# A change to a kernel

A Trainium2 kernel in raw Bass for eight cores. Each change is traced through the code before it is run; then its result is given, and at the end why.

## The inputs

From the reference program:

~~~python
kernel_name = 'mk_conv_preact_d1_conv_nchw384_be76ce'
_drawn_inputs = setup_inputs
def setup_inputs(seed: int = 0):
    np.random.seed(seed)
    _w = jnp.asarray
    def _rec_inputs():
        import jax
        import jax.numpy as jnp
        _gk = jax.random.key(seed)
        x = -4.65e-05 + 0.9999 * jax.random.normal(jax.random.fold_in(_gk, 1), (2, 384, 256, 256), jnp.float32)
        return x
    x = _rec_inputs()
    def _L0_conv_setup():
        import jax, jax.numpy as jnp
        import numpy as np
        B, DIM, H, W = (2, 384, 256, 256)
        HID = DIM * 1
        P = 8
        key = jax.random.key(seed)
        k0, k1, k2, k3, k4 = jax.random.split(key, 5)
        x = jax.random.normal(k0, (B, DIM, H, W), jnp.float32)
        fft_filter = jax.random.normal(k1, (HID, P, P // 2 + 1), jnp.float32)
        w_in = jax.random.normal(k2, (HID, DIM), jnp.float32) * (1.0 / np.sqrt(DIM))
        w_dw = jax.random.normal(k3, (HID, 1, 3, 3), jnp.float32) * (1.0 / 3.0)
        w_out = jax.random.normal(k4, (DIM, HID // 2), jnp.float32) * (1.0 / np.sqrt(HID // 2))
        return {'x': x, 'fft_filter': fft_filter, 'w_in': w_in, 'w_dw': w_dw, 'w_out': w_out}
    _L0_conv_all = _L0_conv_setup()
    _L0_conv_in = {k: v for k, v in _L0_conv_all.items() if k in ('fft_filter', 'w_in', 'w_dw', 'w_out', )}
    del _L0_conv_all
    return {
        "x": x,
        "L0_conv_fft_filter": _L0_conv_in["fft_filter"],
        "L0_conv_w_in": _L0_conv_in["w_in"],
        "L0_conv_w_dw": _L0_conv_in["w_dw"],
        "L0_conv_w_out": _L0_conv_in["w_out"],
    }
def setup_inputs(seed=0):
    import zlib
    import numpy as np
    out = dict(_drawn_inputs(seed))
    spreads = {}
    factors = {}
    for name, (base, spread) in spreads.items():
        noise = np.random.default_rng([zlib.crc32(name.encode()), seed]).standard_normal(out[name].shape)
        drawn = base * np.exp(spread * noise) if base else spread * noise
        out[name] = jnp.asarray(drawn.astype(out[name].dtype))
    for name, factor in factors.items():
        out[name] = (out[name] * factor).astype(out[name].dtype)
    return out
~~~

## The kernel

This version passes the check below. Parts that the changes do not touch are left out, as marked.

~~~python
from contextlib import ExitStack
import concourse.bass as bass
from concourse import mybir
F32 = mybir.dt.float32
F32R = mybir.dt.float32r
ALU = mybir.AluOpType
ACT = mybir.ActivationFunctionType
P = 128
EDGE = 8
NB, CH, H, W = 2, 384, 256, 256
CORES = 8
SIDE = H // 2
KT = CH // P
GROUPS = 32
CPG = CH // GROUPS
EPS = 1e-5
SR = 2 * EDGE
OWN = SIDE // SR
STRIPS = OWN + 1
TW = SIDE + 2
NPAIR = 4
PARTS = SIDE // (NPAIR * EDGE)
GROUPS_X = OWN * PARTS + 2
PC = NPAIR * EDGE
MOST = NPAIR + 1
UNIT = 2
XRING = 6
STRIP_PAIRS = PARTS * NPAIR
PAIRS = OWN * STRIP_PAIRS + 2 * NPAIR + 1
LAST_ROWS = 2
ROWS = SIDE + 1
UNITS = -(-PAIRS // UNIT)
AHEAD = 3
BXRING = AHEAD + 2
TFRING = 2 * NPAIR + 1
STASH = 24
KEPT = STASH - 2
PRE = STASH + AHEAD
LOW_BY_VECTOR = range(PRE, 2 * STRIP_PAIRS + NPAIR)
def rests_before(n):
    return n - len(range(LOW_BY_VECTOR.start, min(max(n, LOW_BY_VECTOR.start), LOW_BY_VECTOR.stop)))
F_BANKS, M_BANKS, O_BANKS = 3, 2, 3
EARLY = 16
BN = 512
CHUNK = 2048
LEFT = H * W - STASH * P
HEAD = LEFT % CHUNK
SIZES = [HEAD] + LEFT // CHUNK * [CHUNK]
NCHUNK = len(SIZES)
IN_PIECES = KT * NCHUNK - 2
RING = 6
SMALL_FROM, UNITS_FROM, SPLITS_AT = 2, 8, 8
ENTRIES = 1 + LEFT // BN
MERGED = 22
HID2 = CH // 2
LO = HID2 - P
def stash_unit_chunk(u):
    return UNITS_FROM + 3 * u // 2
def stash_pairs_at(n):
    return [p for p in range(STASH) if stash_unit_chunk(p // UNIT) + 1 + p % UNIT == n]
def entries_before(c):
    return 1 + sum(SIZES[:c]) // BN
def has_more(g):
    return g == GROUPS_X - 1
def pairs_of(g):
    first = g // PARTS * STRIP_PAIRS + g % PARTS * NPAIR
    return range(first, first + NPAIR + has_more(g)) if g < GROUPS_X else range(0)
def part_of(n):
    g = min(n // NPAIR, GROUPS_X - 1)
    return g, n - g * NPAIR
FIRST_COLS = 3 * PC // 2
WINDOWS = ([(0, 1, SR - 1, 0, FIRST_COLS), (0, 1, SR - 1, FIRST_COLS, SIDE - FIRST_COLS)]
           + [(S, 0, SR, 0, SIDE) for S in range(1, OWN - 1)]
           + [(OWN - 1, 0, SR // 2, 0, SIDE), (OWN - 1, SR // 2, SR // 2, 0, SIDE), (OWN, 0, LAST_ROWS, 0, SIDE)])
NW = len(WINDOWS)
TENSOR_WINDOWS = (NW - 3, NW - 2, NW - 1)
SUMMED_AFTER = {(NW - 3, 1): (NW - 3,), (NW - 3, PARTS - 1): (NW - 2, NW - 1)}
PRODUCT_LATER = {0: 1, **{w: 0 for w in range(1, NW - 3)}}
OUT_SLOTS = {1: (5, 6, 7, 8, 9, 10, 11, 12, 12, 13, 13, 14),
# ... lines 80 to 82 left out
def win_strip(w):
    return WINDOWS[w][0]
def win_first(w):
    return WINDOWS[w][1]
def win_rows(w):
    return WINDOWS[w][2]
def area(w):
    _, r0, nr, c0, nc = WINDOWS[w]
    return slice(r0, r0 + nr), slice(c0, c0 + nc)
def chunks(w):
    _, r0, nr, _, cols = WINDOWS[w]
    per = 512 // cols
    return [(max(r, r0), min(r + per, r0 + nr)) for r in range(r0 // per * per, r0 + nr, per)]
def out_products(w, p, i):
    if not 0 <= w < NW:
        return []
    every = [(m, n) for m in range(KT) for n in range(len(chunks(w)))]
    slots = OUT_SLOTS[w + 1]
    if len(every) != len(slots):
        slots = [slots[j * len(slots) // len(every)] for j in range(len(every))]
    return [job for job, slot in zip(every, slots) if slot == p * MOST + i]
def products_before(w):
    return sum(KT * len(chunks(v)) for v in range(w))
def there_before(w):
    def meet(v):
        return all(a.start < b.stop and b.start < a.stop for a, b in zip(area(v), area(w)))
    return max([v + 1 for v in range(w) if meet(v)], default=0)
def half_rows(w, h):
    mid = win_rows(w) // 2 if win_rows(w) > LAST_ROWS else 0
    return slice(0, mid) if h == 0 else slice(mid, win_rows(w))
def bank_jobs(S, p):
    g = S * PARTS + p
    inverses = [("t", S, p, k) for k in range(KT)] if g < GROUPS_X else []
    inverses += [("right", S)] if g < GROUPS_X and has_more(g) else []
    slots = [[] for _ in range(MOST)]
    few = len(pairs_of(g + 1)) < NPAIR
    for i, name in enumerate(inverses):
        slots[1 if few or S == 0 else min(i, 2)].append(name)
    for i in range(MOST):
        slots[i] += [("y", S - 1, m, c) for m, c in out_products(S - 1, p, i)]
    return slots
COLUMNS = {"t": 4 * 3, "right": 5, "y": 20}
PAIR_COLUMNS = 40
# ... lines 126 to 138 left out
def _bank_uses():
    use, n = {}, 0
    for S in range(NW + 1):
        for p in range(PARTS):
            names = sum(bank_jobs(S, p), [])
            for w in SUMMED_AFTER.get((S, p), ()):
                names += [("taps", w, c) for c in range(len(chunks(w)))]
            for name in names:
                use[name] = n
                n += 1
    return use
USE = _bank_uses()
DMA_TAPS = {2: ((0, 1), (0, -1)), 0: ((0, 1), (0, -1))}
DMA_WINDOWS = range(2, NW - 3)
SUM_IN = {2: 0, 0: 1}
TMPS = 2
LATE = range(1, NW - 3)
def dma_taps(tile, w):
    return DMA_TAPS.get(tile, ()) if w in DMA_WINDOWS else ()
def dma_before(w):
    return sum(v < w for v in DMA_WINDOWS)
def products_made(w, tile, i):
    return 4 * dma_before(w) + list(DMA_TAPS).index(tile) * 2 + i + 1
def vector_first(w):
    return 2 if 2 <= w < NW - 3 else 0
def vector_taps(tile, w):
    if tile == 1 and w in TENSOR_WINDOWS:
        return 0
    return (9 if tile == vector_first(w) else 8) - len(dma_taps(tile, w))
def centers_before(tile, w):
    return sum(tile != vector_first(v) and not (tile == 1 and v in TENSOR_WINDOWS) for v in range(w))
def taps_before(tile, w):
    return sum(vector_taps(tile, v) for v in range(w))
def conv_kernel(nc, x_head, x_all, x_px, x_own, w_in, w_out, w_dw, filt, dft, dft_t, select, group_mean, diag, out):
    with ExitStack() as ctx:
        def sb(name, shape, dt=F32):
            return ctx.enter_context(nc.sbuf_tensor(name, shape, dt))
        def sem(name):
            return ctx.enter_context(nc.semaphore(name))
        t_buf = sb("t_buf", [P, 2, KT, SR + 2, TW])
        with nc.sbuf_tensor("kept", [P, KEPT, 2, CH], F32R) as kept:
            pass
        acc = sb("acc", [P, KT, SR, SIDE])
        g1_hi = sb("g1_hi", [P, SR, SIDE], F32R)
        g1_lo = sb("g1_lo", [P, SR, SIDE], F32R)
        g2 = sb("g2", [P, SR, SIDE], F32R)
# ... lines 185 to 221 left out
        ps = ctx.enter_context(nc.psum_tensor("ps", [P, 8, 512], F32))
# ... lines 223 to 260 left out
        g_ready = sem("g_ready")
        g1_ready = sem("g1_ready")
        g2_ready = sem("g2_ready")
# ... lines 264 to 269 left out
        def wait(eng, s, value):
            if value > 0:
                eng.wait_ge(s, value)
        def hi_of(n):
            return kept[:, n, 0] if n < KEPT else bx_hi[:, n % BXRING]
        def lo_of(n):
            return kept[:, n, 1] if n < KEPT else bx_lo[:, n % BXRING]
        def t_whole(S):
            return (USE["t", S, PARTS - 1, KT - 1] if S < OWN else USE["right", S]) + 1
        def dw_ops(w, k):
            strip, r0, nr, c0, cols = WINDOWS[w]
            dst = acc[:, k, r0:r0 + nr, c0:c0 + cols]
            centers, by_dmas, others = [], [], []
            for di in (-1, 0, 1):
                for dj in (-1, 0, 1):
                    if k == 1 and w in TENSOR_WINDOWS:
                        continue
                    op = (dst, t_buf[:, strip % 2, k, r0 + 1 + di:r0 + 1 + di + nr, c0 + 1 + dj:c0 + 1 + dj + cols],
                          taps[:, k, (di + 1) * 3 + dj + 1:(di + 1) * 3 + dj + 2])
                    by_dma = (di, dj) in dma_taps(k, w)
                    (centers if (di, dj) == (0, 0) else by_dmas if by_dma else others).append(op)
            return centers, by_dmas, others
        def tap_diag(tap):
            return xt[:].rearrange("p u q c -> p (u q c)")[:, tap * P:(tap + 1) * P]
        def tmp_of(w, k, i):
            return tmp[:, SUM_IN[k] if i == 0 else 1 - SUM_IN[k], area(w)[0]]
        def gelu2(w):
            rows, cols = area(w)
            if w == 0:
                return tmp[P - LO:P, 0, rows, cols]
            return t_buf[P - LO:P, win_strip(w) % 2, 2, rows, 1 + cols.start:1 + cols.stop]
        def t_there(w):
            return USE["t", 0, 1, KT - 1] + 1 if w == 0 else t_whole(win_strip(w))
        y_last = xt[:, XRING - 1].rearrange("p q c -> p (q c)").rearrange("p (m r c) -> p m r c", m=KT, r=LAST_ROWS)
        def y_of(w, m):
            if w == NW - 1:
                return y_last[:, m]
            rows, cols = area(w)
            if w == NW - 2:
                return tmp[:, m // 2, SR // 2 * (m % 2):SR // 2 * (m % 2 + 1)]
            return y[:, m, rows, cols]
        def own(x, w, m):
            first, cols = win_strip(w) * SR - 1 + win_first(w), area(w)[1]
            return x[m, :, first:first + win_rows(w), cols]
        def bank(use):
            return ps[:, F_BANKS + M_BANKS + use % O_BANKS]
        def dft_bank(n):
            return ps[:, n % F_BANKS, 0:CH]
        def mix_bank(n):
            return ps[:, F_BANKS + n % M_BANKS, 0:CH]
        def t_bank(S, p, k):
            cols = PC if S < OWN else 2 * PC
            rows = SR if S < OWN else LAST_ROWS
            return bank(USE["t", S, p, k])[:, 0:rows * cols].rearrange("p (r c) -> p r c", c=cols)
        block = ctx.enter_context(nc.Block())
        @block.sync
        def _(sp):
# ... lines 327 to 334 left out
            def load(u):
                if u >= UNITS:
                    return
                if u >= XRING:
                    sp.wait_ge(b_done, (u - XRING + 1) * UNIT)
                pairs = min(UNIT, PAIRS - u * UNIT)
                sp.dma_start(xt[:, u % XRING, 0:pairs].rearrange("p q c -> p (q c)"), x_px[u, :, 0:pairs * CH]
                             ).then_inc(xt_in[u % XRING], 16)
            def store(w, m):
                if not 0 <= w < NW:
                    return
                if w >= NW - 2:
                    sp.wait_ge(emptied, USE["y", w, m, len(chunks(w)) - 1] + 1)
                elif w == NW - 3:
                    sp.wait_ge(late_res_in[m], 16)
                else:
                    sp.wait_ge(res_in[m], (w + 1) * 16)
                sp.dma_start(own(out, w, m), y_of(w, m)).then_inc(stored[m] if w < NW - 3 else late_stored, 16)
            def load_late_x():
                sp.wait_ge(gelu_ready, (NW - 3) * 2)
                sp.wait_ge(b_done, PAIRS)
                for w in (NW - 2, NW - 1):
                    for m in range(KT):
                        sp.dma_start(y_of(w, m), own(x_own, w, m)).then_inc(late_x_in, 16)
            for n in range(KT * NCHUNK):
                at = 2 * (n - SMALL_FROM)
                for dst, src in small[max(at, 0):max(at + 2, 0)]:
                    sp.dma_start(dst, src).then_inc(set_in, 16)
                for u in range(STASH // UNIT):
                    if n == stash_unit_chunk(u):
# ... lines 365 to 403 left out
        def _(pool):
            nc.gpsimd.memset(wo2_lo[0:P - LO].bitcast(F32), 0.0).then_inc(wo2_padded, 1)
            pool.wait_ge(stat_ready, KT)
            nc.gpsimd.memset(t_buf[:, :, :, :, 0:TW:TW - 1], 0.0).then_inc(zeroed, 1)
            nc.gpsimd.memset(t_buf[:, 0, :, 1, 1:TW - 1], 0.0).then_inc(zeroed, 1)
            nc.gpsimd.memset(pool_s[:], 0.0).then_inc(pool_step, 1)
            def add_x(w, m):
                if not 0 <= w < NW - 2:
                    return
                pool.wait_ge(emptied, USE["y", w, m, len(chunks(w)) - 1] + 1)
                pool.dma_start(y_of(w, m), own(x_own, w, m), accum_op=ALU.add
                               ).then_inc(res_in[m] if w < NW - 3 else late_res_in[m], 16)
            fences = [0]
            def fence():
                fences[0] += 1
                pool.wait_ge(pool_step, fences[0])
                nc.gpsimd.tensor_tensor(pool_s[:, 1:2], pool_s[:, 0:1], pool_s[:, 0:1], ALU.add).then_inc(pool_step, 1)
            def add_pair(w, k):
                if not dma_taps(k, w):
                    return
                pool.wait_ge(tmp_ready, products_made(w, k, 1))
                fence()
                pool.dma_start(tmp_of(w, k, 0), tmp_of(w, k, 1), accum_op=ALU.add).then_inc(pair_in[k], 16)
            def add_taps(w, k):
                if not dma_taps(k, w):
                    return
                pool.wait_ge(tap[k], taps_before(k, w + 1))
                pool.wait_ge(pair_in[k], dma_before(w + 1) * 16)
                fence()
                pool.dma_start(acc[:, k, *area(w)], tmp_of(w, k, 0), accum_op=ALU.add).then_inc(tap_in[k], 16)
            for S in range(NW + 1):
                add_pair(S, 2)
# ... lines 436 to 442 left out
        def _(pe):
            pe.wait_ge(set_in, 176)
            nc.tensor.matmul(ps[:, 7, 0:CH], sel_s, filt_s, start=True, stop=True).then_inc(filter_made, 1)
            def group_sum(n, bank):
                pe.wait_ge(gs, (1, 6)[n])
                nc.tensor.matmul(ps[:, bank, 0:1], gmean_s, gst[:, (0, 3)[n]:(1, 4)[n]],
                                 start=True, stop=True).then_inc(gp, 1)
            def mean_share(bank):
                pe.wait_ge(gs, 13)
                for k in range(KT):
                    for c in range(KT):
                        mm = nc.tensor.matmul(ps[:, bank, k:k + 1], wi[:, c, k * P:(k + 1) * P], gst[:, 11:12],
                                              start=(c == 0), stop=(c == KT - 1))
                mm.then_inc(gp, 1)
            def forward(n):
                if n >= PAIRS:
                    return
                u, q = divmod(n, UNIT)
                if q == 0:
                    pe.wait_ge(xt_in[u % XRING], (u // XRING + 1) * 16)
                wait(pe, lo_ready, n - F_BANKS + 1)
                for k in range(KT):
                    mm = nc.tensor.matmul(dft_bank(n)[:, k * P:(k + 1) * P],
                                          xt[:, u % XRING, q, k * P:(k + 1) * P], dft_s[:],
                                          start=(k == 0), stop=(k == KT - 1))
                mm.then_inc(b_done, 1)
            def rest(n):
                if n >= PAIRS or n in LOW_BY_VECTOR:
                    return
                if n == 0:
                    pe.wait_ge(diag_ready, 1)
                pe.wait_ge(bx_ready, n + 1)
                if n < STASH:
                    pe.wait_ge(ac_done, n + 1)
                nc.tensor.matmul(dft_bank(n), minus_one[:], hi_of(n), start=False, stop=True,
                                 skip_group_check=True).then_inc(rest_done, 1)
            def mix(n):
                pe.wait_ge(lo_ready, n + 1)
                wait(pe, tf_ready, n - M_BANKS + 1)
                for k in range(KT):
                    hi = hi_of(n)[:, k * P:(k + 1) * P]
                    lo = lo_of(n)[:, k * P:(k + 1) * P]
                    if n == 0:
                        pe.wait_ge(wi_split, 2 * (k + 1))
                    nc.tensor.matmul(mix_bank(n), hi, wi_hi[:, k], start=(k == 0), stop=False)
                    nc.tensor.matmul(mix_bank(n), hi, wi_lo[:, k], start=False, stop=False)
                    mm = nc.tensor.matmul(mix_bank(n), lo, wi_hi[:, k], start=False, stop=(k == KT - 1))
                mm.then_inc(a_done, 1)
            def through_mixing(n):
                if n + AHEAD >= PRE:
                    forward(n + AHEAD)
                mix(n)
                if n + AHEAD - 1 >= PRE:
                    rest(n + AHEAD - 1)
            by_patch = dftt_s[:].rearrange("f (a r c) -> f a r c", a=2, c=EDGE)
            def inverse(S, p, k):
# ... lines 499 to 518 left out
            def inverse_right(S):
                use = USE["right", S]
                pairs = pairs_of(GROUPS_X - 1)
                wait(pe, emptied, use - O_BANKS + 1)
                px = dftt_s[:].rearrange("f (r c) -> f r c", c=EDGE)[:, EDGE - 2:EDGE + LAST_ROWS, 0]
                for k in range(KT):
                    mm = nc.tensor.matmul(bank(use)[:, k * SR:k * SR + px.shape[1]],
                                          tf[:, pairs[NPAIR] % TFRING, k * P:(k + 1) * P], px,
                                          start=True, stop=True)
                mm.then_inc(d_done, 1)
            def outward(w, m, n):
                if (m, n) == (0, 0):
                    pe.wait_ge(g1_ready, (w + 1) * 2)
                    pe.wait_ge(g2_ready, (w + 1) * 2)
                use = USE["y", w, m, n]
                wait(pe, emptied, use - O_BANKS + 1)
                r0, r1 = chunks(w)[n]
                cols = area(w)[1]
                c = cols.stop - cols.start
                o = bank(use)[:, 0:(r1 - r0) * c].rearrange("p (r c) -> p r c", c=c)
                mw = slice(m * P, (m + 1) * P)
                nc.tensor.matmul(o, wo1_hi[:, mw], g1_hi[:, r0:r1, cols], start=True, stop=False)
                nc.tensor.matmul(o, wo1_lo[:, mw], g1_hi[:, r0:r1, cols], start=False, stop=False)
                nc.tensor.matmul(o, wo1_hi[:, mw], g1_lo[:, r0:r1, cols], start=False, stop=False)
                nc.tensor.matmul(o, wo2_hi[:, mw], g2[:, r0:r1, cols], start=False, stop=False)
                nc.tensor.matmul(o, wo2_lo[:, mw], g2[:, r0:r1, cols],
                                 start=False, stop=True).then_inc(w_done, 1)
            def bank_job(name, *which):
                {"t": inverse, "right": inverse_right, "y": outward}[name](*which)
            def sum_taps(w):
                pe.wait_ge(diag_made, 9)
                pe.wait_ge(emptied, t_there(w))
                pe.wait_ge(halo_ready, win_strip(w) * KT)
                for n, (r0, r1) in enumerate(chunks(w)):
                    use = USE["taps", w, n]
                    wait(pe, emptied, use - O_BANKS + 1)
                    o = bank(use)[:, 0:(r1 - r0) * SIDE].rearrange("p (r c) -> p r c", c=SIDE)
                    for tap in range(9):
                        di, dj = tap // 3, tap % 3
                        mm = nc.tensor.matmul(o, tap_diag(tap),
                                              t_buf[:, win_strip(w) % 2, 1, r0 + di:r1 + di, dj:dj + SIDE],
                                              start=(tap == 0), stop=(tap == 8))
                    mm.then_inc(summed, 1)
            for n in range(PRE):
                forward(n)
                rest(n)
            for n in range(2):
                group_sum(n, 4 + n)
            for n in pairs_of(0):
                through_mixing(n)
            mean_share(6)
            pe.wait_ge(wo_split, 4)
            pe.wait_ge(wo2_padded, 1)
            for S in range(NW + 1):
                for p in range(PARTS):
                    pairs = pairs_of(S * PARTS + p + 1)
                    for i, jobs in enumerate(bank_jobs(S, p)):
                        if i < len(pairs):
                            through_mixing(pairs[i])
                        for job in jobs:
                            bank_job(*job)
                    for w in SUMMED_AFTER.get((S, p), ()):
                        sum_taps(w)
        @block.scalar
        def _(act):
            def evacuate_forward(n):
                if n >= PAIRS:
                    return
                act.wait_ge(b_done, n + 1)
                if n < STASH:
                    first = dft_bank(n).rearrange("p (k a f) -> p k a f", k=KT, a=2)[:, :, :, 0]
                    nc.scalar.activation(dcs[:, :, n], first, ACT.Identity)
                if n - BXRING >= KEPT:
                    act.wait_ge(a_done, n - BXRING + 1)
                nc.scalar.activation(hi_of(n), dft_bank(n), ACT.Identity).then_inc(bx_ready, 1)
            def evacuate_rest(n):
                if n >= PAIRS or n in LOW_BY_VECTOR:
                    return
                act.wait_ge(rest_done, rests_before(n) + 1)
                if n == LOW_BY_VECTOR.stop:
                    act.wait_ge(lo_ready, n)
                nc.scalar.activation(lo_of(n), dft_bank(n), ACT.Identity).then_inc(lo_ready, 1)
            def buffer_free(S, k):
                if S >= 2:
                    w = S - 1
                    act.wait_ge(tap[k], taps_before(k, w + 1))
                    if k == 2:
                        act.wait_ge(g_ready, w * 2 + 1)
            def evacuate_inverse(S, p, k):
                done = KT * (S * PARTS + p)
                rows, cols = (LAST_ROWS, 2 * PC) if S == OWN else (SR, PC)
                act.wait_ge(d_done, done + k + 1)
                if p == 0:
                    buffer_free(S, k)
                nc.scalar.activation(t_buf[:, S % 2, k, 2:2 + rows, 1 + p * cols:1 + (p + 1) * cols],
                                     t_bank(S, p, k), ACT.Identity, bias=beta[:, k:k + 1]).then_inc(emptied, 1)
            def evacuate_right(S):
                act.wait_ge(d_done, KT * GROUPS_X + 1)
                rows = 2 + LAST_ROWS
                for k in range(KT):
                    last = nc.scalar.activation(t_buf[:, S % 2, k, 0:rows, TW - 1],
                                                bank(USE["right", S])[:, k * SR:k * SR + rows],
                                                ACT.Identity, bias=beta[:, k:k + 1])
                last.then_inc(emptied, 1)
            def evacuate_out(w, m, n):
# ... lines 624 to 630 left out
                r0, r1 = chunks(w)[n]
                dst = y_of(w, m)[:, r0 - win_first(w):r1 - win_first(w)]
                c = dst.shape[2]
                nc.scalar.activation(dst, bank(USE["y", w, m, n])[:, 0:(r1 - r0) * c
                                                                  ].rearrange("p (r c) -> p r c", c=c),
                                     ACT.Identity).then_inc(emptied, 1)
            def evacuate(name, *which):
                {"t": evacuate_inverse, "right": evacuate_right, "y": evacuate_out}[name](*which)
            def halo(S, k):
                if not 1 <= S < STRIPS:
                    return
                act.wait_ge(emptied, t_whole(S - 1))
                buffer_free(S, k)
                nc.scalar.activation(t_buf[:, S % 2, k, 0:2, 0:TW - 1], t_buf[:, (S - 1) % 2, k, SR:SR + 2, 0:TW - 1],
                                     ACT.Identity).then_inc(halo_ready, 1)
            def make_diag():
                act.wait_ge(b_done, PAIRS)
                for n in range(9):
                    nc.scalar.activation(tap_diag(n), minus_one[:].bitcast(F32), ACT.Copy,
                                         scale=taps[:, 1, n:n + 1]).then_inc(diag_made, 1)
            def evacuate_taps(w, n):
                act.wait_ge(summed, sum(len(chunks(v)) for v in TENSOR_WINDOWS if v < w) + n + 1)
                if n == 0:
                    act.wait_ge(g1_ready, there_before(w) * 2)
                r0, r1 = chunks(w)[n]
                sums = bank(USE["taps", w, n])[:, 0:(r1 - r0) * SIDE].rearrange("p (r c) -> p r c", c=SIDE)
                nc.scalar.activation(acc[:, 1, r0:r1], sums, ACT.Copy, scale=-1.0).then_inc(emptied, 1)
            def center(w, k, h):
                if not 0 <= w < NW:
                    return
                if h == 0:
                    act.wait_ge(emptied, t_there(w))
                    wait(act, halo_ready, win_strip(w) * KT)
                    wait(act, (g_ready, g1_ready, g2_ready)[k], there_before(w) * 2)
                    if w == 0:
                        act.wait_ge(a_done, acc_free)
                dst, src, weight = dw_ops(w, k)[0][0]
                rows = half_rows(w, h)
                if rows.stop > rows.start:
                    ins = nc.scalar.activation(dst[:, rows], src[:, rows], ACT.Copy, scale=weight)
                if h == 1:
                    ins.then_inc(center_ready[k], 1)
            def product(w, k, i, h):
                if not dma_taps(k, w):
                    return
                if h == 0:
# ... lines 677 to 682 left out
                    else:
                        act.wait_ge((pair_in if i == 0 else tap_in)[2], dma_before(w + 1) * 16)
                _, src, weight = dw_ops(w, k)[1][i]
                rows = half_rows(w, h)
                ins = nc.scalar.activation(tmp_of(w, k, i)[:, rows], src[:, rows], ACT.Copy, scale=weight)
                if h == 1:
                    ins.then_inc(tmp_ready, 1)
            def gelu(w, k, h):
                if not 0 <= w < NW:
                    return
                if h == 0:
                    if dma_taps(k, w):
                        act.wait_ge(tap_in[k], dma_before(w + 1) * 16)
                    else:
                        act.wait_ge(tap[k], taps_before(k, w + 1))
                src = (acc[:, 0] if k == 0 else acc[0:LO, 2])[:, *area(w)]
                dst = src if k == 0 else gelu2(w)
                rows = half_rows(w, h)
                if rows.stop > rows.start:
                    ins = nc.scalar.activation(dst[:, rows], src[:, rows], ACT.Gelu)
                if h == 1:
                    ins.then_inc(gelu_ready, 1)
            def leading_part(w, k, h):
                if not 0 <= w < NW:
                    return
                if h == 0:
                    act.wait_ge(g_ready, w * 2 + (2 if k == 1 else 1))
                    wait(act, w_done, products_before(there_before(w)))
                    if w == 0:
                        act.wait_ge(a_done, g_free)
                half = slice(0, P) if k == 1 else slice(P - LO, P)
                rows = slice(win_first(w) + half_rows(w, h).start, win_first(w) + half_rows(w, h).stop)
                at = half, rows, area(w)[1]
                if rows.stop > rows.start:
                    ins = nc.scalar.activation((g1_hi if k == 1 else g2)[at], acc[:, k][at], ACT.Identity)
                if h == 1:
                    ins.then_inc(g1_ready if k == 1 else g2_ready, 1)
            for n in range(PRE):
                evacuate_forward(n)
                evacuate_rest(n)
            act.wait_ge(gs, 7)
            nc.scalar.activation(gst[:, 5:6], gst[:, 4:5], ACT.Sqrt).then_inc(ga, 1)
            act.wait_ge(zeroed, 2)
            act.wait_ge(beta_ready, 1)
            for S in range(NW + 1):
                w = S
                def halves(task, *which):
                    return [lambda h=h: task(*which, h) for h in range(2)]
                def whole(task, *which):
                    return [lambda: task(*which)]
                l1, l2 = halves(leading_part, w - 1, 1), halves(leading_part, w, 2)
                c0, c1, c2 = (halves(center, w, k) for k in range(KT))
                if w in TENSOR_WINDOWS:
                    c1 = [lambda n=n, w=w: evacuate_taps(w, n) for n in range(len(chunks(w)))]
                m = [halves(product, w, k, i) for k in DMA_TAPS for i in range(2)]
                g0, g2nd = halves(gelu, w, 0), halves(gelu, w, 2)
                h0, h1, h2 = (whole(halo, S, k) for k in range(KT))
                if w == 0:
                    between = (
                        MOST * ([],),
                        ([], [], c2[:1], c2[1:], []),
                        (c1[:1], c1[1:], [], [], []),
                        ([], [], g2nd[:1], g2nd[1:], []),
                    )
                elif w == NW:
                    between = (MOST * ([],),) * PARTS
                elif w == NW - 3:
# ... lines 750 to 786 left out
                for p in range(PARTS):
                    pairs = pairs_of(S * PARTS + p + 1)
                    for i in range(MOST):
                        if i < len(pairs) and pairs[i] + AHEAD >= PRE:
                            evacuate_forward(pairs[i] + AHEAD)
                        for task in between[p][i]:
                            task()
                        if i < len(pairs) and pairs[i] + AHEAD - 1 >= PRE:
                            evacuate_rest(pairs[i] + AHEAD - 1)
                        for job in bank_jobs(S, p)[i]:
                            evacuate(*job)
        @block.vector
        def _(dve):
            def split_weights():
                dve.wait_ge(set_in, 176)
                nc.vector.tensor_copy(minus_one[:], diag_s).then_inc(diag_ready, 1)
                for k, hi in enumerate((wo1_hi, wo2_hi)):
                    nc.vector.tensor_copy(hi[:], wo_raw[:, k]).then_inc(wo_split, 1)
                dve.wait_ge(wo_split, 2)
                for k, (hi, lo) in enumerate(((wo1_hi, wo1_lo), (wo2_hi, wo2_lo))):
                    rows = slice(P - LO if k else 0, P)
                    nc.vector.tensor_tensor(lo[rows], wo_raw[rows, k], hi[rows].bitcast(F32),
                                            ALU.subtract).then_inc(wo_split, 1)
                dve.wait_ge(filter_made, 1)
                nc.vector.tensor_copy(fil[:], ps[:, 7, 0:CH]).then_inc(fil_ready, 1)
            def kept_statistics(n):
                dve.wait_ge(bx_ready, n + 1)
                both = dft_bank(n).rearrange("p (k a f) -> p k a f", k=KT, a=2)
                for k in range(KT):
                    ins = nc.vector.bn_stats(ac_st[:, k, n * 6:(n + 1) * 6], both[:, k, :, 1:])
                ins.then_inc(ac_done, 1)
            made = [0]
            def few_link(ins):
                made[0] += 1
                ins.then_inc(few_made, 1)
                dve.wait_ge(few_made, made[0])
            def kept_entry(k):
# ... lines 824 to 826 left out
                few_link(nc.vector.bn_aggr(few_mv[:, 2:4], few_st))
                few_link(nc.vector.tensor_tensor(few[10], few[0], few[0], ALU.mult))
                few_link(nc.vector.tensor_tensor(few[11], few[10], few[1], ALU.add))
                few_link(nc.vector.tensor_scalar(few[12], few[3], float(STASH), None, ALU.mult))
                few_link(nc.vector.tensor_scalar(few[13], few[11], STASH * (P - 2) / 2, None, ALU.mult))
                for half in range(2):
                    at = 3 * half
                    few_link(nc.vector.memset(bnst[:, at:at + 1], STASH * P / 2))
                    few_link(nc.vector.tensor_scalar(bnst[:, at + 1:at + 2], few[2], 1 / EDGE, None, ALU.mult))
                    few_link(nc.vector.tensor_tensor(bnst[:, at + 2:at + 3], few[12], few[13], ALU.add))
            last = entries_before(MERGED) - 1
            aggregated = bnst[:, last * 6:]
            for n in range(KT * NCHUNK):
# ... lines 840 to 847 left out
                for i in range(SIZES[c] // BN):
                    if n >= IN_PIECES:
                        dve.wait_ge(piece_in[n - IN_PIECES][i], 16)
                    at = (entries_before(c) + i) * 6
                    ins = nc.vector.bn_stats(bnst[:, at:at + 6],
                                             ring[:, n % RING, i * BN:(i + 1) * BN])
                ins.then_inc(chunk_used, 1)
                for pair in stash_pairs_at(n):
                    kept_statistics(pair)
                if k == KT - 1 and c == MERGED - 1:
# ... lines 858 to 861 left out
                    for half in range(2):
                        at = 3 * half
                        nc.vector.memset(aggregated[:, at:at + 1], seen / 2).then_inc(merged, 1)
                        nc.vector.tensor_copy(aggregated[:, at + 1:at + 2], mv[:, k, 0:1]).then_inc(merged, 1)
                        nc.vector.tensor_scalar(aggregated[:, at + 2:at + 3], mv[:, k, 1:2], seen / 2, None,
                                                ALU.mult).then_inc(merged, 1)
                if c == NCHUNK - 1:
                    if k == 0:
# ... lines 870 to 876 left out
            def link(ins):
                done[0] += 1
                ins.then_inc(gs, 1)
                dve.wait_ge(gs, done[0])
            v = [gst[:, n:n + 1] for n in range(12)]
            link(nc.vector.tensor_reduce(v[0], mv[:, :, 0], mybir.AxisListType.X, ALU.add))
            dve.wait_ge(gp, 1)
            link(nc.vector.tensor_scalar(v[9], ps[:, 4, 0:1], -1.0, None, ALU.mult))
            link(nc.vector.tensor_scalar(off[:, 0], mv[:, :, 0], v[9], None, ALU.add))
            link(nc.vector.tensor_tensor(off[:, 1], off[:, 0], off[:, 0], ALU.mult))
            link(nc.vector.tensor_tensor(off[:, 2], off[:, 1], mv[:, :, 1], ALU.add))
            link(nc.vector.tensor_reduce(v[3], off[:, 2], mybir.AxisListType.X, ALU.add))
# ... lines 889 to 891 left out
            link(nc.vector.reciprocal(v[6], v[5]))
            link(nc.vector.tensor_tensor(v[7], v[6], v[6], ALU.mult))
            link(nc.vector.tensor_tensor(v[8], v[7], v[4], ALU.mult))
            link(nc.vector.tensor_scalar(v[7], v[8], -0.5, 1.5, ALU.mult, ALU.add))
            link(nc.vector.tensor_tensor(v[10], v[6], v[7], ALU.mult))
            for k in range(KT):
                nc.vector.tensor_scalar(wi_hi[:, k], wi[:, k], v[10], None, ALU.mult).then_inc(wi_split, 1)
                dve.wait_ge(wi_split, 2 * k + 1)
                nc.vector.scalar_tensor_tensor(wi_lo[:, k], wi[:, k], v[10], wi_hi[:, k].bitcast(F32),
                                               ALU.mult, ALU.subtract).then_inc(wi_split, 1)
            link(nc.vector.tensor_tensor(v[11], v[9], v[10], ALU.mult))
            dve.wait_ge(zeroed, 2)
            dve.wait_ge(fil_ready, 1)
            def filtered(n):
                dve.wait_ge(a_done, n + 1)
                if n >= TFRING:
                    g = part_of(n - TFRING)[0]
                    dve.wait_ge(d_done, (g + 1) * KT + has_more(g))
                nc.vector.tensor_tensor(tf[:, n % TFRING], mix_bank(n), fil[:], ALU.mult).then_inc(tf_ready, 1)
                low_part(n + AHEAD)
            def low_part(n):
                if n not in LOW_BY_VECTOR:
                    return
                dve.wait_ge(bx_ready, n + 1)
                if n == LOW_BY_VECTOR.start:
                    dve.wait_ge(lo_ready, n)
                wait(dve, a_done, n - BXRING + 1)
                nc.vector.tensor_tensor(bx_lo[:, n % BXRING], dft_bank(n), bx_hi[:, n % BXRING].bitcast(F32),
                                        ALU.subtract).then_inc(lo_ready, 1)
            def window(w):
                def first(k, op):
                    dst, src, weight = op
                    dve.wait_ge(emptied, t_there(w))
                    wait(dve, halo_ready, win_strip(w) * KT)
                    wait(dve, g_ready if k == 0 else g2_ready, there_before(w) * 2)
                    if w == 0:
                        dve.wait_ge(a_done, acc_free)
                    nc.vector.tensor_scalar(dst, src, weight, None, ALU.mult).then_inc(tap[k], 1)
                def other(k, n, op):
                    dst, src, weight = op
                    if n == 0 and k != vector_first(w):
                        dve.wait_ge(center_ready[k], centers_before(k, w + 1))
                    wait(dve, tap[k], taps_before(k, w) + n)
                    nc.vector.scalar_tensor_tensor(dst, src, weight, dst, ALU.mult, ALU.add).then_inc(tap[k], 1)
                def product(k):
                    dve.wait_ge(gelu_ready, w * 2 + (2 if k == 0 else 1))
                    if k == 0:
                        if w in TENSOR_WINDOWS:
                            dve.wait_ge(emptied, USE["taps", w, len(chunks(w)) - 1] + 1)
                        else:
                            dve.wait_ge(tap[1], taps_before(1, w + 1))
                        a = acc[:, 1, *area(w)]
                        nc.vector.tensor_tensor(a, a, acc[:, 0, *area(w)], ALU.mult).then_inc(g_ready, 1)
                    else:
                        a = acc[P - LO:P, 2, *area(w)]
                        nc.vector.tensor_tensor(a, a, gelu2(w), ALU.mult).then_inc(g_ready, 1)
                todo = []
                for k in range(KT):
                    centers, _, others = dw_ops(w, k)
                    steps = [lambda k=k, o=centers[0]: first(k, o)] if k == vector_first(w) else []
                    n0 = len(steps)
                    steps += [lambda k=k, n=n, o=o, n0=n0: other(k, n + n0, o) for n, o in enumerate(others)]
                    todo.append(steps)
                a, b, c = todo
                if w >= NW - 3:
                    return c, a, [lambda: product(2), lambda: product(0)]
                if w >= 2:
                    return c + a + b[:4], b[4:], [lambda: product(2), lambda: product(0)]
                ops = a[:-2]
                for n in range(2):
                    ops += a[len(a) - 2 + n:len(a) - 1 + n] + c[n:n + 1]
                c = c[2:]
                ops += c[:-3]
                for n in range(3):
                    ops += c[len(c) - 3 + n:][:1] + b[n:n + 1]
                b = b[3:]
                return ops, b, [lambda: product(2), lambda: product(0)]
            def rest_of_g(w, k):
                dve.wait_ge(g1_ready if k == 1 else g2_ready, w * 2 + 1)
                wait(dve, w_done, products_before(there_before(w)))
                if k == 1:
                    nc.vector.tensor_tensor(g1_lo[:, *area(w)], acc[:, 1, *area(w)],
                                            g1_hi[:, *area(w)].bitcast(F32), ALU.subtract).then_inc(g1_ready, 1)
                else:
                    nc.vector.tensor_tensor(g2[0:LO, *area(w)], acc[P - LO:P, 2, *area(w)],
                                            g2[P - LO:P, *area(w)].bitcast(F32), ALU.subtract).then_inc(g2_ready, 1)
            def plus_x(w, i):
                m, n = divmod(i, len(chunks(w)))
                use = USE["y", w, m, n]
                if i == 0:
                    dve.wait_ge(late_x_in, 2 * KT * 16)
                dve.wait_ge(emptied, use)
                dve.wait_ge(w_done, products_before(w) + i + 1)
                r0, r1 = chunks(w)[n]
                y_rows = y_of(w, m)[:, r0 - win_first(w):r1 - win_first(w)]
                nc.vector.tensor_tensor(y_rows, bank(use)[:, 0:(r1 - r0) * SIDE].rearrange("p (r c) -> p r c", c=SIDE),
                                        y_rows, ALU.add).then_inc(emptied, 1)
            for n in pairs_of(0):
                filtered(n)
            dve.wait_ge(gp, 3)
            nc.vector.tensor_tensor(beta[:], ps[:, 6, 0:KT], taps[:, :, 9], ALU.mult).then_inc(beta_ready, 1)
            for S in range(NW + 1):
                w = S
                ops = []
                if w < NW - 3:
                    most, b, products = window(w)
                    ops = most + products[:1] + b + products[1:]
                rests = [lambda w=w, k=k: rest_of_g(w - 1, k) for k in (2, 1)]
                if w == NW - 3:
                    c, a, half = window(w)
                    own_rests = [lambda w=w, k=k: rest_of_g(w, k) for k in (2, 1)]
                    ops = c[:2] + rests[1:] + c[2:] + a[:3] + half[:1] + a[3:] + own_rests[:1]
                elif w == NW - 2:
# ... lines 1005 to 1025 left out
                if w in PRODUCT_LATER:
                    late = ops.pop()
                at = 0
                for p in range(PARTS):
                    pairs = pairs_of(S * PARTS + p + 1)
                    for i in range(len(pairs) + 1):
# ... lines 1032 to 1035 left out
                        elif S == OWN:
                            done = min(part * 0.45, 1) if p == 0 else 1
                        until = max(at, int(len(ops) * done + 1e-6))
                        for op in ops[at:until]:
                            op()
                        at = until
                        if i < len(pairs):
                            filtered(pairs[i])
# ... lines 1044 to 1075 left out
def kernel(x, L0_conv_fft_filter, L0_conv_w_in, L0_conv_w_dw, L0_conv_w_out):
# ... lines 1077 to 1087 left out
    for b in range(NB):
        for c in range(CORES // NB):
# ... lines 1090 to 1093 left out
            for q in range(STASH):
                S, at = divmod(q, STRIP_PAIRS)
                outside[S * SR:(S + 1) * SR, at * EDGE:(at + 1) * EDGE] = False
            left = mine[inner][:, outside].reshape(KT, P, LEFT)
            n = SIDE // EDGE + 1
            patches = mine[inner, :n * EDGE, :n * EDGE].reshape(CH, n, EDGE, n, EDGE).transpose(1, 3, 2, 4, 0)
            patches = patches.reshape(n, n, EDGE * EDGE, CH)
            px = np.zeros((UNITS, P, UNIT, CH), np.float32)
            for g in range(GROUPS_X):
                S, p = g // PARTS, g % PARTS
                for q in range(NPAIR + has_more(g)):
# ... lines 1105 to 1108 left out
                    else:
                        pair = patches[n - 1, 2 * (p * NPAIR + q):2 * (p * NPAIR + q) + 2]
                    u, at = divmod(pairs_of(g)[q], UNIT)
                    px[u, :pair.shape[0] * EDGE * EDGE, at] = pair.reshape(-1, CH)
            maps.append({
                "x_head": np.ascontiguousarray(left[:, :, :HEAD]),
                "x_all": np.ascontiguousarray(left[:, :, HEAD:].reshape(KT, P, LEFT // CHUNK, CHUNK).transpose(0, 2, 1, 3)),
                "x_px": px.reshape(UNITS, P, UNIT * CH),
                "x_own": np.ascontiguousarray(mine[:, :ROWS, :SIDE].reshape(KT, P, ROWS, SIDE)),
                "w_dw": np.ascontiguousarray(np.concatenate([taps.reshape(CH, 9), filt[:, 0, 0:1]], axis=1)),
                "filt": np.ascontiguousarray(filt.reshape(CH, -1).T),
# ... lines 1120 to 1124 left out
    args = [nc.dram_tensor(f"in_{n}", maps[0][n].shape, mybir.dt.from_np(maps[0][n].dtype),
                           kind="ExternalInput").ap() for n in names]
    out = nc.dram_tensor("out", (KT, P, ROWS, SIDE), F32, kind="ExternalOutput").ap()
# ... lines 1128 to 1140 left out
~~~

## The check

Each version is built for the chip and then run in the instruction-level simulator with its race detector on. The run must end, and the outputs must be finite and agree with the reference within bounds. A version can fail by a data race, a semaphore race, a deadlock, NaN or inf, wrong values, a read of memory that it has not written, or a refusal by the build. The simulator fills memory that was never written with NaN and refuses most reads of bytes that still belong to an earlier tile.

## Change 1, to the kernel above

~~~diff
--- before.py
+++ after.py
@@ -561,7 +561,9 @@
                     mm.then_inc(summed, 1)
             for n in range(PRE):
                 forward(n)
-                rest(n)
+                if n:
+                    rest(n - 1)
+            rest(PRE - 1)
             for n in range(2):
                 group_sum(n, 4 + n)
             for n in pairs_of(0):
@@ -719,7 +721,9 @@
                     ins.then_inc(g1_ready if k == 1 else g2_ready, 1)
             for n in range(PRE):
                 evacuate_forward(n)
-                evacuate_rest(n)
+                if n:
+                    evacuate_rest(n - 1)
+            evacuate_rest(PRE - 1)
             act.wait_ge(gs, 7)
             nc.scalar.activation(gst[:, 5:6], gst[:, 4:5], ACT.Sqrt).then_inc(ga, 1)
             act.wait_ge(zeroed, 2)
@@ -918,9 +922,12 @@
                 wait(dve, a_done, n - BXRING + 1)
                 nc.vector.tensor_tensor(bx_lo[:, n % BXRING], dft_bank(n), bx_hi[:, n % BXRING].bitcast(F32),
                                         ALU.subtract).then_inc(lo_ready, 1)
+            def owned(w, at):
+                return at[:, :, 0:SIDE - 1] if 3 <= w < NW - 1 else at
             def window(w):
                 def first(k, op):
                     dst, src, weight = op
+                    dst, src = owned(w, dst), owned(w, src)
                     dve.wait_ge(emptied, t_there(w))
                     wait(dve, halo_ready, win_strip(w) * KT)
                     wait(dve, g_ready if k == 0 else g2_ready, there_before(w) * 2)
@@ -929,6 +936,7 @@
                     nc.vector.tensor_scalar(dst, src, weight, None, ALU.mult).then_inc(tap[k], 1)
                 def other(k, n, op):
                     dst, src, weight = op
+                    dst, src = owned(w, dst), owned(w, src)
                     if n == 0 and k != vector_first(w):
                         dve.wait_ge(center_ready[k], centers_before(k, w + 1))
                     wait(dve, tap[k], taps_before(k, w) + n)
@@ -940,11 +948,11 @@
                             dve.wait_ge(emptied, USE["taps", w, len(chunks(w)) - 1] + 1)
                         else:
                             dve.wait_ge(tap[1], taps_before(1, w + 1))
-                        a = acc[:, 1, *area(w)]
-                        nc.vector.tensor_tensor(a, a, acc[:, 0, *area(w)], ALU.mult).then_inc(g_ready, 1)
+                        a = owned(w, acc[:, 1, *area(w)])
+                        nc.vector.tensor_tensor(a, a, owned(w, acc[:, 0, *area(w)]), ALU.mult).then_inc(g_ready, 1)
                     else:
-                        a = acc[P - LO:P, 2, *area(w)]
-                        nc.vector.tensor_tensor(a, a, gelu2(w), ALU.mult).then_inc(g_ready, 1)
+                        a = owned(w, acc[P - LO:P, 2, *area(w)])
+                        nc.vector.tensor_tensor(a, a, owned(w, gelu2(w)), ALU.mult).then_inc(g_ready, 1)
                 todo = []
                 for k in range(KT):
                     centers, _, others = dw_ops(w, k)
@@ -970,11 +978,11 @@
                 dve.wait_ge(g1_ready if k == 1 else g2_ready, w * 2 + 1)
                 wait(dve, w_done, products_before(there_before(w)))
                 if k == 1:
-                    nc.vector.tensor_tensor(g1_lo[:, *area(w)], acc[:, 1, *area(w)],
-                                            g1_hi[:, *area(w)].bitcast(F32), ALU.subtract).then_inc(g1_ready, 1)
+                    lo, whole, hi = (owned(w, at[:, *area(w)]) for at in (g1_lo, acc[:, 1], g1_hi))
+                    nc.vector.tensor_tensor(lo, whole, hi.bitcast(F32), ALU.subtract).then_inc(g1_ready, 1)
                 else:
-                    nc.vector.tensor_tensor(g2[0:LO, *area(w)], acc[P - LO:P, 2, *area(w)],
-                                            g2[P - LO:P, *area(w)].bitcast(F32), ALU.subtract).then_inc(g2_ready, 1)
+                    lo, whole, hi = (owned(w, at[:, *area(w)]) for at in (g2[0:LO], acc[P - LO:P, 2], g2[P - LO:P]))
+                    nc.vector.tensor_tensor(lo, whole, hi.bitcast(F32), ALU.subtract).then_inc(g2_ready, 1)
             def plus_x(w, i):
                 m, n = divmod(i, len(chunks(w)))
                 use = USE["y", w, m, n]
~~~

### Trace

1. The diff, hunk by hunk.
   - PE prologue: `rest(n)` becomes `rest(n - 1)`, with a trailing `rest(PRE - 1)`. It touches banks 0 to 2, `rest_done`, `b_done`.
   - ACT prologue: the same shift of `evacuate_rest`. It touches `bx_ready`, `lo_ready`.
   - New helper `owned`, cutting to `0:SIDE - 1` when `3 <= w < NW - 1`; used in `first`.
   - `other`: the same cut of `dst`, `src`.
   - `product`: the same cut of `acc` tiles 0, 1, 2 and of `gelu2(w)`.
   - `rest_of_g`: the same cut of `g1_lo`, `g1_hi`, `g2`, `acc`.

2. Constants. `OWN` = 128/16 = 8, `PARTS` = 4, `PRE` = 27, `LOW_BY_VECTOR` = 27..35. `WINDOWS` has 2 + 6 + 3 entries, so `NW` = 11. `owned` cuts windows 3 to 9. Windows 0, 1, 2 and 10 stay whole.

3. Does the shifted prologue deadlock? PE now issues f0, f1, r0, f2, r1, f3, r2, up to f26, r25, r26. ACT issues ef0, ef1, er0, ef2, er1, up to ef26, er25, er26.
   - First trips: r0 waits `diag_ready`, `bx_ready` 1 and `ac_done` 1. ef0 needs only f0, and the statistics need only `bx_ready` 1. er0 waits `rest_done` 1. f3 waits `lo_ready` 1, from er0, which stands before ef3 on ACT.
   - Middle trip, n = 12: f12 waits `lo_ready` 10 (er9). ACT reaches er9 just after ef10, which needs f10, already issued. r11 waits `bx_ready` 12 from ef11; ef11 follows er9, and er9 needs r9, issued before f11.
   - Last: f26 waits `lo_ready` 24 (er23). er23 follows ef24; r23 follows f24, which waits `lo_ready` 22. No cycle appears.

4. Can the statistics loop on DVE, the loads on sync and the new order close a loop? `kept_statistics(23)` waits `bx_ready` 24, hence f23, hence er20, none of which needs f24. Only r23 now stands behind f24, which needs unit 12. `load(12)` waits `b_done` >= (12 - 6 + 1) * 2 = 14, long reached. The lines that issue it are left out, but f24 had to run in this prologue before the change too. In the printed lines the DVE stream does not wait for `lo_ready` 24 before finishing its chunks; `kept_entry` is partly left out. Nothing circular is visible.

5. Is a dft bank overwritten or read across engines? f(n) takes bank n % 3 after `lo_ready` n - 2, so pair n - 3 has been drained twice, and its statistics preceded its rest. While DVE reads bank n, ACT has finished ef(n) (`bx_ready`) and er(n) cannot start until r(n), which waits `ac_done`. ACT and PE then use other banks. The Trainium skill's PSUM page puts the collision at one bank and quadrant, and the accesses are separated by bank.

6. Does r(n - 1) with `start=False` after f(n) still accumulate? The PSUM page says a first matmul clears the bits of its own 2 KiB bank only. f(n) lies in another bank, so the bits of pair n - 1 remain set and the addition holds.

7. The handover to the steady state: `through_mixing(24)` issues forward(27) and no rest, since 26 < 27. r26 and er26 run exactly once, in the trailing lines. `lo_ready` reaches 27 from ACT alone, then DVE waits `lo_ready` 27 before adding for pair 27. `bx_hi` slots for 22..26 are 2, 3, 4, 0, 1, distinct. Counting is intact.

8. Is column 127 of windows 3 to 9 needed? `evacuate_inverse` writes at most column 1 + 127 = 128 of `t_buf`. Column `TW - 1` = 129 is zeroed by gpsimd, and only `evacuate_right` fills it, in strip 8, rows 0:4. So the kernel above already lacked the right neighbour in column 127 for windows 1 to 9.
   - By `own`, window 9 ends at output row 7*16 - 1 + 8 + 7 = 126, and window 10 covers rows 127 and 128.
   - A core emits 129 rows by 128 columns. Four rotated pieces of 129 by 127 leave a 2 by 2 centre, which is what column 127 of rows 127 and 128 would fill. That layout is an inference, as the gathering lines of `kernel` are left out. The zeroed neighbour shows on its own that the column was not correct data there.
   - Window 10 is not cut.

9. Does column 126 read anything the cut removed? Its sources are `t_buf` columns 126 to 128, filled by ACT and not by the cut operations. The channel products are per column in `outward`, so column 127 of `g1_lo` or `g2` cannot leak.

10. Are column 127's bytes written before they are read? PE reads `g1_lo` and `g2` whole; windows 0 to 2 are uncut, and window 2 writes all 16 rows and 128 columns. `acc` tiles 0, 1 and 2 were likewise complete after window 2. Nothing unwritten is met.

11. Can the stale column become inf? For windows 3 to 7 tile 2 has its first tap on DVE, so `acc[:, 2, :, 127]` keeps its old value and gains `tmp` once per window from the accumulating DMA: five additions, no multiplication, since `product` is cut too. Tile 0 gets a fresh ACT center there. In windows 8 and 9 it keeps a stale value and goes through Gelu again. All stay finite.

12. Do the stale reads race? The new pair is window 2's DVE write of tile 2, column 127, against window 3's accumulate. `first` of window 3 waits `g2_ready` 6, which `rest_of_g(2, 2)` completes after `product`; the DMA then waits `tap[2]`. For tile 0, `other` waits `center_ready` before raising `tap[0]`, so the accumulate follows the ACT center; `gelu` then waits `tap_in`. For tile 1, `leading_part` waits `g_ready`, after taps that waited for the center. Successive accumulates are chained through `tap_in`, `gelu`, `leading_part` and `g2_ready`. Every increment remains.

13. Operand legality: each cut operand is three-dimensional, so `at[:, :, 0:127]` applies; shapes agree at 16 (or 8) by 127. Start partitions are unchanged: inputs both at 64, or both at 0. The generator expressions are unpacked at once. Slicing a view such as `acc[:, 1]` again matches what `gelu` does with `acc[:, 0]`. `bitcast` keeps four bytes.

14. Weighing: the riskiest new access is the accumulate onto stale column 127 of tile 2, closed by `wait(dve, g_ready if k == 0 else g2_ready, there_before(w) * 2)` together with the wait on `tap[k]`. The remaining doubt is the unseen gathering on the host, with the zero column as evidence that it drops column 127. The forecast is that the version passes.

Verdict before the run: it passes the check (chance of passing: 90 in 100).

### Result

The version passed the check. It also gave the right result on a Trainium2 chip.

## Why change 1 passed

A near version read memory that it had not written, or went out of bounds:

~~~text
RuntimeError: Attempt to read data for sbuf tensor acc (id: 8) accessed memory that's potentially conflicting with
  - kept (line 179, 
~~~

From that version to this one:

~~~diff
--- before.py
+++ after.py
@@ -562,5 +562,7 @@
             for n in range(PRE):
                 forward(n)
-                rest(n)
+                if n:
+                    rest(n - 1)
+            rest(PRE - 1)
             for n in range(2):
                 group_sum(n, 4 + n)
@@ -720,5 +722,7 @@
             for n in range(PRE):
                 evacuate_forward(n)
-                evacuate_rest(n)
+                if n:
+                    evacuate_rest(n - 1)
+            evacuate_rest(PRE - 1)
             act.wait_ge(gs, 7)
             nc.scalar.activation(gst[:, 5:6], gst[:, 4:5], ACT.Sqrt).then_inc(ga, 1)
@@ -920,5 +924,5 @@
                                         ALU.subtract).then_inc(lo_ready, 1)
             def owned(w, at):
-                return at[:, :, 0:SIDE - 1] if 2 <= w < NW - 1 else at
+                return at[:, :, 0:SIDE - 1] if 3 <= w < NW - 1 else at
             def window(w):
                 def first(k, op):
~~~

The riskiest place is the first whole-width read of `acc`, which is laid over the released `kept`. Windows 0 and 1 are `(0, 1, SR - 1, ...)`: they fill rows 1 to 15, columns 0 to 47 and 48 to 127. Row 0 is first written by window 2. In tile 2, `vector_first(2)` is 2, so that first write is the vector `tensor_scalar` in `first`, which goes through `owned`.

The passing line is `if 3 <= w < NW - 1`, so window 2 still writes all 16 rows and 128 columns. In windows 3 to 9 column 127 then holds only finite numbers, stale or partly summed.

The near version had `2 <= w`. There, row 0, column 127 of tile 2 keeps the bytes of `kept`. By the printed waits the first whole-width user is the accumulating DMA onto `acc[:, k, *area(w)]` in `add_taps`, which reads its destination; `gelu` and `leading_part` follow. The message names `acc` and `kept` but not the instruction. The near version's prologue also differs: those lines use `kept` and not `acc`, but they are the ones of the first kernel, which passes the check.

The deciding rule, that the simulator refuses most reads of bytes still belonging to an earlier tensor, comes from the stated check and the message. Which bytes are concerned comes from the code.

The trace in hindsight. The forecast was right. Step 10 decided it: windows 0 to 2 stay uncut and window 2 writes 16 rows by 128 columns, so the bytes exist before any whole read. It did not say that row 0 is missing from windows 0 and 1, which is what makes the bound of 3 necessary.



Step 8 rested on a guess about the host gathering in `kernel`, and step 4 on the partly unseen `kept_entry`. The result settles both as far as the check and the one chip run go: dropping column 127 does not spoil the output, and the shifted prologue ends without deadlock.

To carry over. When the writes of a tile laid over a released tensor are narrowed from some loop index on, check that earlier iterations wrote every row and column that the unnarrowed readers still take, the edge row skipped by the first windows included.
